# A change to a kernel

A Trainium2 kernel in Tile for eight cores. Each change is traced through the code before it is run; then its result is given, and at the end why.

## The inputs

From the reference program:

~~~python
kernel_name = 'mk_adj_preln_d1_adj_r2_a31870'
_drawn_inputs = setup_float32
def setup_float32(seed: int=0):
    np.random.seed(seed)
    _w = jnp.asarray
    def _rec_inputs():
        import jax
        import jax.numpy as jnp
        _gk = jax.random.key(0)
        x = -0.001547 + 1.001 * jax.random.normal(jax.random.fold_in(_gk, 1), (1354, 64), jnp.float32)
        _w = (1.0 + jnp.arange(1354, dtype=jnp.float32)) ** (-0.5)
        _w = _w / _w.mean()
        _pij = jnp.clip(0.0118168 * _w[:, None] * _w[None, :], 0.0, 1.0)
        _a = jax.random.uniform(jax.random.fold_in(_gk, 2), (1354, 1354)) < _pij
        _a = jnp.logical_or(_a, jnp.eye(1354, dtype=bool))
        _af = _a.astype(jnp.float32)
        _af = _af * jax.random.uniform(jax.random.fold_in(_gk, 3), (1354, 1354), jnp.float32, 0.05, 1)
        adj = _af
        return (x, adj)
    x, adj = _rec_inputs()
    def _L0_gnn_setup():
        import jax, jax.numpy as jnp
        import numpy as np
        def _laplacian(A):
            d = jnp.sum(A, axis=-1)
            dinv = 1.0 / jnp.sqrt(d)
            return A * dinv[:, None] * dinv[None, :]
        def _poly(A, theta):
            t = jax.nn.sigmoid(theta)
            N = A.shape[-1]
            P = jnp.eye(N, dtype=A.dtype)
            seg = P
            for i in range(theta.shape[0]):
                seg = seg @ A
                P = P + seg * t[i]
            return P
        key = jax.random.key(0)
        k1, k2, k3, k4 = jax.random.split(key, 4)
        N, DIN, DOUT, K_CHEB = (2048, 64, 64, 2)
        return {'x': jax.random.normal(k1, (N, DIN), dtype=jnp.float32), 'A': jax.random.uniform(k2, (N, N), dtype=jnp.float32), 'theta': jax.random.normal(k3, (K_CHEB,), dtype=jnp.float32), 'W': jax.random.normal(k4, (DOUT, DIN), dtype=jnp.float32) / np.float32(np.sqrt(DIN)), 'b': jnp.zeros((DOUT,), dtype=jnp.float32), 'k': 4}
    _L0_gnn_all = _L0_gnn_setup()
    _L0_gnn_in = {k: v for k, v in _L0_gnn_all.items() if k in ('theta', 'W', 'b')}
    del _L0_gnn_all
    return {'x': x, 'adj': adj, 'L0_gnn_theta': _L0_gnn_in['theta'], 'L0_gnn_W': _L0_gnn_in['W'], 'L0_gnn_b': _L0_gnn_in['b']}
def setup_float32(seed=0):
    import zlib
    import numpy as np
    out = dict(_drawn_inputs(seed))
    spreads = {'L0_gnn_b': (0.0, 0.1)}
    factors = {'L0_gnn_theta': 64.0}
    for name, (base, spread) in spreads.items():
        noise = np.random.default_rng([zlib.crc32(name.encode()), seed]).standard_normal(out[name].shape)
        drawn = base * np.exp(spread * noise) if base else spread * noise
        out[name] = jnp.asarray(drawn.astype(out[name].dtype))
    for name, factor in factors.items():
        out[name] = (out[name] * factor).astype(out[name].dtype)
    return out
def setup_inputs():
    return {k: jnp.asarray(v).astype(jnp.bfloat16) for k, v in setup_float32(0).items()}
~~~

## The kernel

This version passes the check below.

~~~python
import numpy as np
import ml_dtypes
import concourse.bass as bass
from concourse import mybir
F32 = mybir.dt.float32
BF = mybir.dt.bfloat16
AL = mybir.AluOpType
AF = mybir.ActivationFunctionType
AX = mybir.AxisListType
N = 1354
NT = 11
B2 = 1018
KP = [128] * 8 + [112] * 3
BC = [512, 512, 330]
ZO = [0, 512, 1024, 1258]
ZW = [512, 512, 234, 96]
NEG = -(1.0 - 2.0 ** -22)
SWD = [256, 256, 224]
def input_shard_spec():
    return {}
def kernel(tc, ins, outs):
    nc = tc.nc
    x, A, theta, W, b = (ins[k] for k in ("x", "adj", "L0_gnn_theta", "L0_gnn_W", "L0_gnn_b"))
    out = outs[0]
    bf = ml_dtypes.bfloat16
    ident_tab = nc.inline_tensor(np.eye(128, dtype=np.float32).astype(bf), name="ident_tab")
    e2 = np.zeros((42, 98 + 336), np.float32)
    for i in range(42):
        e2[i, 98 + 112 * (i // 14) + i % 14] = 1.0
    e2_tab = nc.inline_tensor(e2.astype(bf), name="e2_tab")
    with tc.sbuf_pool(name="sb", bufs=1) as sb, tc.psum_pool(name="ps", bufs=1) as ps, tc.manual_schedule():
        def T(shape, dt, name):
            return sb.tile(shape, dt, name=name)
        def bank(name, tag, dt=F32):
            return ps.tile([128, 512 if dt == F32 else 1024], dt, name=name, tag=tag)
        pid = nc.sync.partition_id()
        Ac1 = T([128, N], BF, "Ac1")
        T2f = T([128, N], BF, "T2f")
        At = [T([128, NT, BC[i]], BF, f"At{i}") for i in range(3)]
        IB = T([128, 128], BF, "IB")
        E2 = T([106, 224], BF, "E2")
        SW = T([106, 106], F32, "SW")
        th = T([128, 2], BF, "th")
        t = T([128, 2], F32, "t")
        bb = T([128, 64], BF, "bb")
        Wn = T([64, 64], BF, "Wn")
        xo = T([128, 2, 64], BF, "xo")
        zl = T([128, 128], BF, "zl")
        on = T([128, 128], BF, "on")
        zr = T([128, 512], BF, "zr")
        KD = T([128, NT], F32, "KD")
        V2 = T([128, NT], BF, "V2")
        Q2 = T([128, 3, 2], BF, "Q2")
        QA = T([128, 8, 2], BF, "QA")
        qb2 = T([106, 736], F32, "qb2")
        g = T([128, NT, 64], BF, "g")
        YG1 = T([128, 8, 64], BF, "YG1")
        YG2 = T([112, 3, 64], BF, "YG2")
        own_d = T([128, 2], F32, "own_d")
        d1h = T([128, 3], F32, "d1h")
        eps = T([128, 1], F32, "eps")
        d2s = T([106, 1], F32, "d2s")
        dum = T([128, 1], F32, "dum")
        jnk = T([128, N], BF, "jnk")
        jnk2 = T([42, N], BF, "jnk2")
        qb = T([128, N], F32, "qb")
        Z1 = T([128, N], F32, "Z1")
        Z2 = T([106, 736], F32, "Z2")
        def own1(src, c0, c1, i=None):
            i = pid if i is None else i
            return src[0:1024, c0:c1].rearrange("(p c) d -> p c d", c=8)[:, bass.ds(i, 1), :].rearrange(
                "p c d -> p (c d)")
        def own2(src, c0, c1, i=None):
            i = pid if i is None else i
            v = src[B2:N, c0:c1].rearrange("(t c p) d -> t c p d", t=3, c=8)
            return v[:, bass.ds(i, 1), :, :].rearrange("t c p d -> t (c p) d")
        def ktile(ap, s):
            if s < 8:
                return ap[:, 0:1024].rearrange("p (a c) -> p c a", c=8)[:, s, :]
            return ap[:, B2 + 112 * (s - 8):B2 + 112 * (s - 7)]
        hist = []
        def dma(depth, out_, in_, eng=None):
            i = (eng or nc.sync).dma_start(out=out_, in_=in_)
            if depth and len(hist) >= depth:
                tc.add_manual_dep(i.ins, hist[-depth].ins.name, mybir.DependencyInfo(
                    mybir.DependencyClass.Sync, mybir.DependencyReason.DATA), reason="pace loads")
            hist.append(i)
        def load(depth, s0, s1, i, eng=None):
            p = KP[s0]
            c0, c1 = 512 * i, 512 * i + BC[i]
            if s0 < 8:
                src = A[0:1024, c0:c1].rearrange("(a c) d -> a c d", c=8)[:, s0:s1, :]
            else:
                r = B2 + 112 * (s0 - 8)
                src = A[r:r + 112 * (s1 - s0), c0:c1].rearrange("(s a) d -> a s d", a=112)
            dma(depth, At[i][0:p, s0:s1, :], src, eng)
        nc.vector.memset(T2f[32:64, :], 0.0)
        nc.vector.memset(d2s[:], 0.0)
        nc.vector.memset(own_d[:], 1.0)
        nc.gpsimd.memset(zl[:], 0.0)
        nc.gpsimd.memset(zr[:], 0.0)
        nc.gpsimd.memset(KD[:, 8:NT], 1.0)
        nc.gpsimd.memset(eps[:], 1e-5)
        nc.gpsimd.memset(dum[:], 1.0)
        nc.vector.memset(Z2[:], 0.0)
        nc.vector.memset(qb2[:], 0.0)
        nc.vector.memset(SW[:], 0.0)
        nc.vector.memset(E2[:], 0.0)
        nc.vector.memset(on[:], 1.0)
        pidv = nc.vector.partition_id()
        pidg = nc.gpsimd.partition_id()
        nc.gpsimd.dma_start(out=xo[:, 0, :], in_=own1(x, 0, 64, pidg))
        nc.gpsimd.dma_start(out=xo[0:42, 1, :], in_=own2(x, 0, 64, pidg))
        with tc.collective(replica_groups=[list(range(8))], sems=7,
                           shared_outs=[KD[:], V2[:], Q2[:], QA[:], g[:], YG1[:], YG2[:]]) as cc:
            sem = cc.sems
            def gather(i, o1, o2, K1, K2, K):
                i1 = cc.remote_dma_broadcast_einops(K1, o1, remote_sem=sem[i], repeat="R p f -> S p R f")
                i2 = cc.remote_dma_broadcast_einops(K2, o2, remote_sem=sem[i],
                                                    repeat="R (t p) f -> S (R p) t f", sizes={"p": 14})
                cc.wait_inc(sem[i], i1 + i2, acquire=[K[:]])
            nc.gpsimd.dma_start(out=Wn[:], in_=W[:, :])
            dma(0, th[:], theta[:].unsqueeze(0).broadcast_to([128, 2]), nc.scalar)
            dma(0, IB[:], ident_tab[:, :], nc.scalar)
            dma(0, Ac1[:, 0:1024], own1(A, 0, 1024))
            dma(0, T2f[0:42, :], own2(A, 0, N))
            dma(0, Ac1[:, 1024:N], own1(A, 1024, N))
            load(0, 0, 2, 0)
            dma(0, T2f[64:106, 0:1020], own2(A, 4, 1024))
            for s in range(2, NT):
                load(5 if s < 7 else 6, s, s + 1, 0)
                if s == 6:
                    dma(6, T2f[64:106, B2:1242], own2(A, 1130, N))
            for s0, s1 in ((0, 1), (1, 2), (2, 3), (3, 4), (4, 5), (5, 6), (6, 8), (8, 10), (10, 11)):
                load(6, s0, s1, 1)
            for s0, s1 in ((0, 2), (2, 4), (4, 6), (6, 8), (8, 10), (10, 11)):
                load(5, s0, s1, 2)
            U1 = [bank(f"U1_{i}", f"u1_{i}") for i in range(3)]
            U2 = [bank(f"U2_{i}", f"u2_{i}") for i in range(3)]
            for u, w in ((U1[0], 512), (U2[0], 256), (U1[1], 512), (U2[1], 256), (U2[2], 256), (U1[2], 512)):
                nc.tensor.matmul(u[:, 0:w], zl[:], zr[:, 0:w], start=True, stop=True, skip_group_check=True)
            def warm(n, w=512, i=2):
                for _ in range(n):
                    nc.tensor.matmul(U1[i][:, 0:w], zl[:], zr[:, 0:w], start=True, stop=True, skip_group_check=True)
            warm(2)
            warm(1, 256)
            nc.scalar.activation(t[:], th[:], AF.Sigmoid)
            nc.scalar.sqrt(dum[:], dum[:])
            AT = T([128, NT, 170], BF, "AT")
            pA = bank("pA0", "A", BF)
            pB = bank("pB0", "B", BF)
            def rowsum(j, src, acc):
                nc.vector.tensor_scalar(out=j, in0=src, scalar1=1.0, scalar2=0.0, op0=AL.mult, op1=AL.add,
                                        accum_out=acc)
            stt = T([128, 2, 6], F32, "stt")
            mv = T([128, 2, 2], F32, "mv")
            rs = T([128, 2], F32, "rs")
            hh = T([128, 2, 64], BF, "hh")
            hT = T([128, 256], BF, "hT")
            WT = T([128, 64], BF, "WT")
            go = T([128, 2, 64], BF, "go")
            xb = T([128, 2, 64], F32, "xb")
            PO = [128, 42]
            nc.vector.memset(hT[:], 0.0)
            nc.vector.memset(WT[:], 0.0)
            rowsum(jnk[:, 0:512], Ac1[:, 0:512], d1h[:, 0:1])
            nc.scalar.activation(jnk[:, 512:1024], Ac1[:, 512:1024], AF.Identity, accum_out=d1h[:, 2:3])
            nc.scalar.activation(jnk[:, 1024:N], Ac1[:, 1024:N], AF.Identity, accum_out=d1h[:, 1:2])
            rowsum(jnk2[:], T2f[0:42, :], own_d[0:42, 1:2])
            nc.vector.scalar_tensor_tensor(out=own_d[:, 0:1], in0=d1h[:, 0:1], scalar=d1h[:, 1:2], in1=d1h[:, 2:3],
                                           op0=AL.add, op1=AL.add)
            gather(0, own_d[:, 0:1], own_d[0:42, 1:2], KD[:, 0:8].unsqueeze(2), KD[0:112, 8:NT].unsqueeze(2), KD)
            for r in range(2):
                nc.vector.bn_stats(out=stt[0:PO[r], r, :], in_=xo[0:PO[r], r, :])
            for r in range(2):
                nc.vector.bn_aggr(out=mv[0:PO[r], r, :], in_=stt[0:PO[r], r, :])
            for r, eng in ((0, nc.vector), (1, nc.gpsimd)):
                p = PO[r]
                eng.tensor_scalar(out=hh[0:p, r, :], in0=xo[0:p, r, :], scalar1=mv[0:p, r, 0:1], scalar2=0.0,
                                  op0=AL.subtract, op1=AL.max)
            nc.gpsimd.dma_start(out=d2s[64:106, :], in_=own_d[0:42, 1:2])
            for s in range(8):
                nc.tensor.transpose(pA[:, s * 128:(s + 1) * 128], ktile(Ac1[:], s), IB[:])
            for s in range(NT):
                nc.tensor.transpose(pB[0:KP[s], s * 42:(s + 1) * 42], ktile(T2f[0:42, :], s), IB[0:42, 0:42])
            for s in range(8, NT):
                nc.tensor.transpose(pB[0:112, 462 + (s - 8) * 128:462 + (s - 7) * 128], ktile(Ac1[:], s), IB[:])
            def pre1(i):
                nc.scalar.activation(U1[i][:, 0:ZW[i]], Ac1[:, ZO[i]:ZO[i] + ZW[i]], AF.Identity, scale=t[:, 0:1])
            def pre2(i):
                if i < 2:
                    nc.scalar.activation(
                        U2[i][0:106, 0:256].rearrange("p (a c) -> p a c", c=4),
                        T2f[0:106, 512 * i:512 * i + 512].rearrange("p (a c) -> p a c", c=8)[:, :, 0:4],
                        AF.Identity, scale=t[0:106, 0:1])
                else:
                    nc.scalar.activation(U2[i][0:106, 0:224], T2f[0:106, B2:1242], AF.Identity, scale=t[0:106, 0:1])
            nc.scalar.copy(AT[:, 0:4, 42:170], pA[:, 0:512].rearrange("p (s c) -> p s c", c=128))
            nc.scalar.copy(AT[:, 4:8, 42:170], pA[:, 512:1024].rearrange("p (s c) -> p s c", c=128))
            nc.vector.tensor_copy(AT[:, 0:8, 0:42], pB[:, 0:336].rearrange("p (s c) -> p s c", c=42))
            nc.vector.tensor_copy(AT[0:112, 8:NT, 0:42], pB[0:112, 336:462].rearrange("p (s c) -> p s c", c=42))
            nc.scalar.copy(AT[0:112, 8:NT, 42:170], pB[0:112, 462:846].rearrange("p (s c) -> p s c", c=128))
            nc.gpsimd.memset(AT[0:6, 8, :], 0.0)
            for o, a, c in ((0, 0, 0), (64, 168, 56)):
                nc.gpsimd.dma_start(out=E2[o:o + 42, c:c + 168], in_=e2_tab[:, bass.ds(98 + a - pidg * 14, 168)])
            def diag(i):
                lo, hi = 64 * i, 64 * i + 64
                v = U1[i][:].rearrange("p (a c) -> p a c", c=8)[lo:hi, :, bass.ds(pidv, 1)].rearrange(
                    "p a c -> p (a c)")
                nc.vector.scalar_tensor_tensor(out=v, in0=IB[lo:hi, lo:hi], scalar=own_d[lo:hi, 0:1], in1=v,
                                               op0=AL.mult, op1=AL.add)
            rdo = T([128, 2], F32, "rdo")
            sd = T([128, 2], F32, "sd")
            al = T([128, 2], F32, "al")
            ga = T([128, 2], F32, "ga")
            warm(2)
            pf = bank("pf", "A", BF)
            nc.tensor.transpose(pf[0:64, 0:128], hh[:, 0, :], IB[:])
            nc.tensor.transpose(pf[0:64, 128:170], hh[0:42, 1, :], IB[0:42, 0:42])
            nc.tensor.transpose(pf[0:64, 192:256], Wn[:], IB[0:64, 0:64])
            warm(2)
            def matvec(V, nm, tag):
                s_ = bank(nm, tag)
                for c, o in ((0, 42), (1, 0)):
                    for s in range(NT):
                        p = KP[s]
                        nc.tensor.matmul(s_[:, c:c + 1], AT[0:p, s, o:o + 128], V[0:p, s:s + 1],
                                         start=(s == 0), stop=(s == NT - 1))
                return s_
            L = T([128, NT, 170], BF, "L")
            rd = T([128, NT], F32, "rd")
            rdt = T([128, NT], F32, "rdt")
            V1 = T([128, NT], BF, "V1")
            def lscale(s, eng, two=False):
                p = KP[s]
                if two:
                    eng.tensor_scalar(out=L[0:p, s, :], in0=AT[0:p, s, :], scalar1=rd[0:p, s:s + 1],
                                      scalar2=t[0:p, 1:2], op0=AL.mult, op1=AL.mult)
                elif eng is nc.scalar:
                    nc.scalar.activation(L[0:p, s, :], AT[0:p, s, :], AF.Identity, scale=rdt[0:p, s:s + 1])
                else:
                    eng.tensor_scalar_mul(L[0:p, s, :], AT[0:p, s, :], rdt[0:p, s:s + 1])
            def main1(i, ks):
                for s in ks:
                    nc.tensor.matmul(U1[i][:, 0:ZW[i]], L[0:KP[s], s, 42:170],
                                     At[min(i, 2)][0:KP[s], s, ZO[i] - 512 * min(i, 2):ZO[i] - 512 * min(i, 2) + ZW[i]],
                                     start=False, stop=(s == NT - 1), skip_group_check=True)
            def main2(i, ks):
                for s in ks:
                    p = KP[s]
                    kw = dict(start=False, stop=(s == NT - 1), skip_group_check=True)
                    if i < 2:
                        v = At[i][0:p, s, :].rearrange("p (a c) -> p a c", c=8)
                        nc.tensor.matmul(U2[i][0:42, 0:256], L[0:p, s, 0:42], v[:, :, 0:4], **kw)
                        nc.tensor.matmul(U2[i][64:106, 0:256], L[0:p, s, 0:42], v[:, :, 4:8], **kw)
                    else:
                        nc.tensor.matmul(U2[i][0:42, 6:168], L[0:p, s, 0:42], At[2][0:p, s, 0:162], **kw)
                        nc.tensor.matmul(U2[i][64:106, 56:224], L[0:p, s, 0:42], At[2][0:p, s, 162:330], **kw)
            nc.vector.reciprocal(rd[:], KD[:])
            lscale(0, nc.vector, True)
            lscale(1, nc.vector, True)
            nc.vector.tensor_scalar_mul(rdt[:], rd[:], t[:, 1:2])
            nc.scalar.sqrt(V1[:], rd[:])
            pre1(0)
            mv1 = matvec(V1, "mv1", "B")
            nc.vector.reciprocal(rdo[:], own_d[:])
            for s, e in ((2, 0), (3, 1), (4, 0), (5, 0)):
                lscale(s, nc.scalar if e else nc.vector)
            main1(0, range(0, 6))
            Vo = T([128, 2], BF, "Vo")
            be = T([128, 2], F32, "be")
            nc.vector.tensor_mul(Vo[:], mv1[:, 0:2], rdo[:])
            gather(1, Vo[:, 0:1], Vo[0:42, 1:2], V2[:, 0:8].unsqueeze(2), V2[0:112, 8:NT].unsqueeze(2), V2)
            nc.gpsimd.tensor_copy(SW[0:42, 64:106], IB[0:42, 0:42])
            nc.gpsimd.tensor_copy(SW[64:106, 0:42], IB[64:106, 64:106])
            nc.gpsimd.dma_start(out=bb[:], in_=b[:].unsqueeze(0).broadcast_to([128, 64]))
            for s, e in ((6, 1), (7, 0), (8, 0), (9, 1), (10, 0)):
                lscale(s, nc.scalar if e else nc.vector)
            nc.scalar.sqrt(sd[:], own_d[:])
            nc.scalar.copy(hT[0:64, 0:170], pf[0:64, 0:170])
            nc.scalar.copy(WT[0:64, :], pf[0:64, 192:256])
            nc.vector.tensor_scalar_mul(ga[:], sd[:], t[:, 0:1])
            nc.vector.tensor_scalar_mul(al[:], sd[:], t[:, 1:2])
            nc.vector.tensor_mul(be[:], mv1[:, 0:2], ga[:])
            nc.vector.tensor_add(be[:], be[:], own_d[:])
            pre2(0)
            for r in range(2):
                nc.scalar.activation(rs[0:PO[r], r:r + 1], mv[0:PO[r], r, 1:2], AF.Sqrt, bias=eps[0:PO[r], :])
            nc.vector.tensor_copy(d2s[0:42, :], own_d[0:42, 1:2])
            mv2 = matvec(V2, "mv2", "A")
            wv = T([128, 2], F32, "wv")
            qo = T([128, 2], F32, "qo")
            Qo = T([128, 2, 2], BF, "Qo")
            for r in range(2):
                nc.scalar.activation(wv[:, r:r + 1], mv2[:, r:r + 1], AF.Sqrt, scale=al[:, r:r + 1],
                                     bias=be[:, r:r + 1])
            with nc.allow_low_precision("high part of a two-part value"):
                nc.vector.reciprocal(Qo[:, :, 0], wv[:])
            nc.vector.reciprocal(qo[:], wv[:])
            nc.vector.tensor_sub(Qo[:, :, 1], qo[:], Qo[:, :, 0])
            inc = cc.remote_dma_broadcast_einops(QA[:], Qo[:, 0, :], remote_sem=sem[2], repeat="R p f -> S p R f")
            cc.wait_inc(sem[2], inc, acquire=[QA[:]])
            inc = cc.remote_dma_broadcast_einops(Q2[0:112, :, :], Qo[0:42, 1, :], remote_sem=sem[6],
                                                 repeat="R (t p) f -> S (R p) t f", sizes={"p": 14})
            cc.wait_inc(sem[6], inc, acquire=[Q2[:]])
            for r in range(2):
                nc.vector.reciprocal(rs[0:PO[r], r:r + 1], rs[0:PO[r], r:r + 1])
            pre2(1)
            pre1(1)
            pg = bank("pg", "B")
            nc.tensor.matmul(pg[:, 0:64], hT[:, 0:128], WT[:], start=True, stop=True)
            nc.tensor.matmul(pg[:, 64:128], hT[:, 128:256], WT[:], start=True, stop=True)
            nc.scalar.activation(go[:, 0, :], pg[:, 0:64], AF.Identity, scale=rs[:, 0:1])
            nc.scalar.activation(go[0:42, 1, :], pg[0:42, 64:128], AF.Identity, scale=rs[0:42, 1:2])
            main1(0, range(6, NT))
            diag(1)
            pre2(2)
            nc.vector.scalar_tensor_tensor(out=U2[2][0:106, 0:224], in0=E2[:], scalar=d2s[:], in1=U2[2][0:106, 0:224],
                                           op0=AL.mult, op1=AL.add)
            diag(0)
            def qcopy(i, pq):
                nc.scalar.copy(qb[:, 512 * i:512 * i + BC[i]], pq[:, 0:BC[i]])
                c0 = 256 * i
                if i < 2:
                    v = qb[:, 512 * i:512 * i + 512].rearrange("p (a c) -> p a c", c=8)
                    for lo, c in ((0, 0), (64, 4)):
                        nc.gpsimd.tensor_copy(qb2[lo:lo + 42, c0:c0 + 256].rearrange("p (a c) -> p a c", c=4),
                                              v[lo:lo + 42, :, c:c + 4])
                else:
                    nc.gpsimd.tensor_copy(qb2[0:42, c0 + 6:c0 + 168], qb[0:42, 1024:1186])
                    nc.gpsimd.tensor_copy(qb2[64:106, c0 + 56:c0 + 224], qb[64:106, 1186:N])
            def expand01():
                pq = [bank("pq0", "A"), bank("pq1", "B")]
                for s in range(8):
                    for h in range(2):
                        for i in range(2):
                            r = slice(64 * i, 64 * i + 64)
                            nc.tensor.matmul(pq[i][:].rearrange("p (a c) -> p c a", c=8)[:, s, :],
                                             QA[r, s, h:h + 1].broadcast_to([64, 128]), IB[r, r],
                                             start=(h == 0), stop=(h == 1))
                return pq
            def expand2(tag):
                pq = bank("pq2", tag)
                for s in range(8, NT):
                    a = 6 if s == 8 else 0
                    c = B2 + 112 * (s - 8) + a - 1024
                    for h in range(2):
                        nc.tensor.matmul(pq[:, c:c + 112 - a], Q2[0:112, s - 8, h:h + 1].broadcast_to([112, 128]),
                                         IB[0:112, a:112], start=(h == 0), stop=(h == 1))
                return pq
            m1 = T([128, 4, 8], F32, "m1")
            m2 = T([106, 3, 8], F32, "m2")
            c2 = T([106, 16], F32, "c2")
            f1 = T([128, 8], F32, "f1")
            f2 = T([106, 8], F32, "f2")
            def zmul1(i):
                c0, c1 = ZO[i], ZO[i] + ZW[i]
                nc.vector.tensor_mul(Z1[:, c0:c1], U1[i][:, 0:ZW[i]], qb[:, c0:c1])
            def zmax1(i):
                nc.vector.max(out=m1[:, i, :], in_=Z1[:, ZO[i]:ZO[i] + ZW[i]])
            def zmul2(i):
                c0, w = 256 * i, SWD[i]
                nc.vector.tensor_mul(Z2[:, c0:c0 + w], U2[i][0:106, 0:w], qb2[:, c0:c0 + w])
            def zmax2(i):
                nc.vector.max(out=m2[:, i, :], in_=Z2[:, 256 * i:256 * i + SWD[i]])
            M1 = T([128, N], BF, "M1")
            M2 = T([106, 736], BF, "M2")
            MT1 = T([128, NT, 128], BF, "MT1")
            MT2 = T([128, 6, 106], BF, "MT2")
            R2 = T([106, 736], BF, "R2")
            D2 = T([106, 106], BF, "D2")
            R1 = T([128, 336], BF, "R1")
            S1 = T([128, 336], BF, "S1")
            D1 = T([128, 128], BF, "D1")
            nf1 = T([128, 1], F32, "nf1")
            nf2 = T([106, 1], F32, "nf2")
            def mask(Mt, Zt, f, c0, c1):
                nc.vector.scalar_tensor_tensor(out=Mt[:, c0:c1], in0=Zt[:, c0:c1], scalar=f[:, 3:4],
                                               in1=Zt[:, c0:c1], op0=AL.is_ge, op1=AL.mult)
            main2(0, range(0, NT))
            pq = expand01()
            qcopy(0, pq[0])
            qcopy(1, pq[1])
            gather(3, go[:, 0, :], go[0:42, 1, :], g[:, 0:8, :], g[0:112, 8:NT, :], g)
            zmul1(0)
            zmul2(0)
            zmax1(0)
            zmax2(0)
            main2(1, range(0, NT))
            pq2 = expand2("A")
            qcopy(2, pq2)
            U1.append(bank("U1_3", "u2_0"))
            zmul2(1)
            zmax2(1)
            main1(1, range(0, 4))
            pre1(2)
            pre1(3)
            nc.gpsimd.memset(g[0:6, 8, :], 0.0)
            nc.gpsimd.tensor_tensor(out=xb[:, 0, :], in0=xo[:, 0, :], in1=bb[:], op=AL.add)
            nc.gpsimd.tensor_tensor(out=xb[0:42, 1, :], in0=xo[0:42, 1, :], in1=bb[0:42], op=AL.add)
            main2(2, range(NT))
            zmul2(2)
            zmax2(2)
            nc.vector.max(out=c2[:, 0:8], in_=m2[:].rearrange("p a b -> p (a b)"))
            main1(1, range(4, 9))
            s_ = bank("sw", "B")
            nc.tensor.matmul(s_[0:106, 0:8], SW[:], c2[:, 0:8], start=True, stop=True)
            main1(1, range(9, NT))
            nc.vector.tensor_copy(c2[:, 8:16], s_[0:106, 0:8])
            nc.vector.max(out=f2[:], in_=c2[:])
            zmul1(1)
            nc.gpsimd.tensor_scalar_mul(nf2[:], f2[:, 3:4], NEG)
            nc.gpsimd.tensor_scalar(out=D2[:], in0=IB[0:106, 0:106], scalar1=f2[:, 3:4], scalar2=0.5, op0=AL.mult,
                                    op1=AL.mult)
            nc.scalar.activation(R2[:], Z2[:], AF.Relu, bias=nf2[:])
            nc.scalar.activation(M2[:], Z2[:], AF.Sign, bias=nf2[:])
            zmax1(1)
            def rs_trans(pm, k0, ks, X, S, D, n):
                q = len(ks)
                o = pm[:, 0:q * 128].rearrange("p (s c) -> p s c", c=128)[:, :, 0:n]
                nc.tensor.matmul(o, on[0:n, :], D[:].unsqueeze(1).broadcast_to([n, q, n]), start=True, stop=False,
                                 skip_group_check=True)
                for j, (a, b, p) in enumerate(ks):
                    nc.tensor.matmul(o[0:p, j, :], a, IB[0:n, 0:n], start=False, stop=False, skip_group_check=True)
                for j, (a, b, p) in enumerate(ks):
                    nc.tensor.matmul(o[0:p, j, :], b, D[:], start=False, stop=True, skip_group_check=True)
            def mtrans2():
                for lo, hi, tag in ((0, 4, "u2_1"), (4, 6, "u2_2")):
                    pm = bank(f"pm2_{lo}", tag)
                    ks = []
                    for k in range(lo, hi):
                        if k < 4:
                            v = [X[:, 0:512].rearrange("p (a c) -> p c a", c=4)[:, k, :] for X in (R2, M2)]
                        else:
                            v = [X[:, 512 + 112 * (k - 4):624 + 112 * (k - 4)] for X in (R2, M2)]
                        ks.append((v[0], v[1], 128 if k < 4 else 112))
                    rs_trans(pm, lo, ks, R2, M2, D2, 106)
                    p = 128 if lo == 0 else 112
                    nc.scalar.copy(MT2[0:p, lo:hi, :],
                                   pm[0:p, 0:(hi - lo) * 128].rearrange("p (s c) -> p s c", c=128)[:, :, 0:106])
            main1(2, range(0, NT))
            main1(3, range(0, NT))
            zmul1(2)
            zmax1(2)
            mtrans2()
            zmul1(3)
            zmax1(3)
            nc.vector.max(out=f1[:], in_=m1[:].rearrange("p a b -> p (a b)"))
            def mask1(k0, k1):
                if k0 == 8:
                    nc.vector.scalar_tensor_tensor(out=M1[:, 1024:N], in0=Z1[:, 1024:N], scalar=f1[:, 3:4],
                                                   in1=Z1[:, 1024:N], op0=AL.is_ge, op1=AL.mult)
                    return
                z = Z1[:, 0:1024].rearrange("p (a c) -> p a c", c=8)[:, :, k0:k1]
                m = M1[:, 0:1024].rearrange("p (a c) -> p a c", c=8)[:, :, k0:k1]
                nc.vector.scalar_tensor_tensor(out=m, in0=z, scalar=f1[:, 3:4], in1=z, op0=AL.is_ge, op1=AL.mult)
            def mtrans1(tag, ss, eng):
                pm = bank(f"pm1_{ss[0]}", tag, BF)
                for k, s in enumerate(ss):
                    nc.tensor.transpose(pm[0:KP[s], k * 128:(k + 1) * 128], ktile(M1[:], s), IB[:])
                p = KP[ss[0]]
                d, v = MT1[0:p, ss[0]:ss[-1] + 1, :], pm[0:p, 0:len(ss) * 128].rearrange("p (s c) -> p s c", c=128)
                if eng is nc.scalar:
                    nc.scalar.copy(d, v)
                else:
                    nc.vector.tensor_copy(d, v)
            y1 = bank("y1", "B")
            y2 = bank("y2", "u1_2")
            prods = [(k, o, k + (4 if o else 0)) for k in range(4) for o in (0, 64)]
            prods += [(4, 0, 8), (4, 64, 9), (5, 0, 9), (5, 64, 10)]
            yo1 = T([128, 64], BF, "yo1")
            yo2 = T([42, 64], BF, "yo2")
            yt2 = T([42, 64], F32, "yt2")
            first1 = [True]
            def ymm1(ss, last=False):
                for s in ss:
                    nc.tensor.matmul(y1[:, 0:64], MT1[0:KP[s], s, :], g[0:KP[s], s, :], start=first1[0],
                                     stop=(last and s == ss[-1]))
                    first1[0] = False
            nc.gpsimd.tensor_scalar_mul(nf1[:], f1[:, 3:4], NEG)
            nc.gpsimd.tensor_scalar(out=D1[:], in0=IB[:], scalar1=f1[:, 3:4], scalar2=0.5, op0=AL.mult, op1=AL.mult)
            mask1(0, 4)
            mask1(4, 7)
            mask1(7, 8)
            nc.scalar.activation(R1[:], Z1[:, B2:N], AF.Relu, bias=nf1[:])
            nc.scalar.activation(S1[:], Z1[:, B2:N], AF.Sign, bias=nf1[:])
            wp = bank("wp", "u1_1")
            for w in (512, 512, 256):
                nc.tensor.matmul(wp[:, 0:w], zl[:], zr[:, 0:w], start=True, stop=True, skip_group_check=True)
            for k, (c, o, s) in enumerate(prods):
                nc.tensor.matmul(y2[0:42, 0:64], MT2[0:KP[s], c, o:o + 42], g[0:KP[s], s, :], start=(k == 0),
                                 stop=(k == len(prods) - 1))
            nc.scalar.activation(yt2[:], y2[0:42, 0:64], AF.Identity, scale=qo[0:42, 1:2])
            nc.gpsimd.tensor_tensor(out=yo2[:], in0=yt2[:], in1=xb[0:42, 1, :], op=AL.add)
            i2 = cc.remote_dma_broadcast_einops(YG2[:], yo2[:], remote_sem=sem[4],
                                                repeat="R (t p) f -> S (R p) t f", sizes={"p": 14})
            mtrans1("A", (0, 1, 2, 3), nc.vector)
            pm = bank("pm1_8", "u1_0")
            rs_trans(pm, 8, [(R1[:, 112 * k:112 * k + 112], S1[:, 112 * k:112 * k + 112], 112) for k in range(3)],
                     R1, S1, D1, 128)
            nc.scalar.copy(MT1[0:112, 8:NT, :], pm[0:112, 0:384].rearrange("p (s c) -> p s c", c=128))
            mtrans1("u1_1", (4, 5, 6), nc.vector)
            mtrans1("u2_0", (7,), nc.scalar)
            ymm1((0, 1, 2, 3, 8, 9, 10))
            ymm1((4, 5, 6))
            ymm1((7,), True)
            nc.vector.scalar_tensor_tensor(out=yo1[:], in0=y1[:, 0:64], scalar=qo[:, 0:1], in1=xb[:, 0, :],
                                           op0=AL.mult, op1=AL.add)
            i1 = cc.remote_dma_broadcast_einops(YG1[:], yo1[:], remote_sem=sem[5], repeat="R p f -> S p R f")
            cc.wait_inc(sem[4], i2, acquire=[YG2[:]])
            cc.wait_inc(sem[5], i1, acquire=[YG1[:]])
        nc.scalar.dma_start(out=out[1130:N, :].rearrange("(t p) d -> p t d", p=112), in_=YG2[:, 1:3, :])
        nc.scalar.dma_start(out=out[1024:1130, :], in_=YG2[6:112, 0, :])
        nc.sync.dma_start(out=out[0:1024, :].rearrange("(p c) d -> p c d", c=8), in_=YG1[:])
~~~

## The check

Each version is built for the chip and then run in the instruction-level simulator with its race detector on. The run must end, and the outputs must be finite and agree with the reference within bounds. A version can fail by a data race, a semaphore race, a deadlock, NaN or inf, wrong values, a read of memory that it has not written, or a refusal by the build. The simulator fills memory that was never written with NaN and refuses most reads of bytes that still belong to an earlier tile. Tile gives a tile its slot at its first write; tiles of one tag take their slots in the order in which the code first writes them, while other ready work may be reordered; a deadlock over slots is found when the kernel is built. The race detector takes semaphore waits and drains, with what follows from them, as order. Queue order serves between TensorE's matmuls and transposes, except in the row-tile case below; on another engine it does not order a compute instruction's write after an earlier compute instruction's read, whatever the distance. It also counts as data races, when nothing orders them, two engines on one PSUM bank and 32-partition quadrant, reads included; two matmuls from different row tiles of one tiling mode into one bank and quadrant; and two Pool instructions in which different Q7 cores both read or both write the same 16 partitions, the cores being counted from each operand's start partition. A wait on an engine's compute instruction covers its earlier compute instructions. Most reads of SBUF or PSUM bytes last written under another tensor's name are refused, padding included.

## Change 1, to the kernel above

~~~diff
--- before.py
+++ after.py
@@ -128,8 +128,8 @@
             load(0, 0, 2, 0)
             dma(0, T2f[64:106, 0:1020], own2(A, 4, 1024))
             for s in range(2, NT):
-                load(5 if s < 7 else 6, s, s + 1, 0)
-                if s == 6:
+                load(5 if s < 8 else 6, s, s + 1, 0)
+                if s == 3:
                     dma(6, T2f[64:106, B2:1242], own2(A, 1130, N))
             for s0, s1 in ((0, 1), (1, 2), (2, 3), (3, 4), (4, 5), (5, 6), (6, 8), (8, 10), (10, 11)):
                 load(6, s0, s1, 1)
@@ -183,8 +183,9 @@
                 nc.tensor.transpose(pA[:, s * 128:(s + 1) * 128], ktile(Ac1[:], s), IB[:])
             for s in range(NT):
                 nc.tensor.transpose(pB[0:KP[s], s * 42:(s + 1) * 42], ktile(T2f[0:42, :], s), IB[0:42, 0:42])
+            pC = bank("pC0", "u1_2", BF)
             for s in range(8, NT):
-                nc.tensor.transpose(pB[0:112, 462 + (s - 8) * 128:462 + (s - 7) * 128], ktile(Ac1[:], s), IB[:])
+                nc.tensor.transpose(pC[0:112, (s - 8) * 128:(s - 7) * 128], ktile(Ac1[:], s), IB[:])
             def pre1(i):
                 nc.scalar.activation(U1[i][:, 0:ZW[i]], Ac1[:, ZO[i]:ZO[i] + ZW[i]], AF.Identity, scale=t[:, 0:1])
             def pre2(i):
@@ -198,8 +199,10 @@
             nc.scalar.copy(AT[:, 0:4, 42:170], pA[:, 0:512].rearrange("p (s c) -> p s c", c=128))
             nc.scalar.copy(AT[:, 4:8, 42:170], pA[:, 512:1024].rearrange("p (s c) -> p s c", c=128))
             nc.vector.tensor_copy(AT[:, 0:8, 0:42], pB[:, 0:336].rearrange("p (s c) -> p s c", c=42))
+            rd = T([128, NT], F32, "rd")
+            nc.vector.reciprocal(rd[:], KD[:])
             nc.vector.tensor_copy(AT[0:112, 8:NT, 0:42], pB[0:112, 336:462].rearrange("p (s c) -> p s c", c=42))
-            nc.scalar.copy(AT[0:112, 8:NT, 42:170], pB[0:112, 462:846].rearrange("p (s c) -> p s c", c=128))
+            nc.scalar.copy(AT[0:112, 8:NT, 42:170], pC[0:112, 0:384].rearrange("p (s c) -> p s c", c=128))
             nc.gpsimd.memset(AT[0:6, 8, :], 0.0)
             for o, a, c in ((0, 0, 0), (64, 168, 56)):
                 nc.gpsimd.dma_start(out=E2[o:o + 42, c:c + 168], in_=e2_tab[:, bass.ds(98 + a - pidg * 14, 168)])
@@ -213,12 +216,13 @@
             sd = T([128, 2], F32, "sd")
             al = T([128, 2], F32, "al")
             ga = T([128, 2], F32, "ga")
-            warm(2)
+            warm(2, i=1)
             pf = bank("pf", "A", BF)
             nc.tensor.transpose(pf[0:64, 0:128], hh[:, 0, :], IB[:])
             nc.tensor.transpose(pf[0:64, 128:170], hh[0:42, 1, :], IB[0:42, 0:42])
             nc.tensor.transpose(pf[0:64, 192:256], Wn[:], IB[0:64, 0:64])
-            warm(2)
+            U1[2] = bank("U1_2b", "u1_2")
+            warm(1)
             def matvec(V, nm, tag):
                 s_ = bank(nm, tag)
                 for c, o in ((0, 42), (1, 0)):
@@ -228,7 +232,6 @@
                                          start=(s == 0), stop=(s == NT - 1))
                 return s_
             L = T([128, NT, 170], BF, "L")
-            rd = T([128, NT], F32, "rd")
             rdt = T([128, NT], F32, "rdt")
             V1 = T([128, NT], BF, "V1")
             def lscale(s, eng, two=False):
@@ -256,7 +259,6 @@
                     else:
                         nc.tensor.matmul(U2[i][0:42, 6:168], L[0:p, s, 0:42], At[2][0:p, s, 0:162], **kw)
                         nc.tensor.matmul(U2[i][64:106, 56:224], L[0:p, s, 0:42], At[2][0:p, s, 162:330], **kw)
-            nc.vector.reciprocal(rd[:], KD[:])
             lscale(0, nc.vector, True)
             lscale(1, nc.vector, True)
             nc.vector.tensor_scalar_mul(rdt[:], rd[:], t[:, 1:2])
@@ -266,7 +268,7 @@
             nc.vector.reciprocal(rdo[:], own_d[:])
             for s, e in ((2, 0), (3, 1), (4, 0), (5, 0)):
                 lscale(s, nc.scalar if e else nc.vector)
-            main1(0, range(0, 6))
+            main1(0, range(0, 7))
             Vo = T([128, 2], BF, "Vo")
             be = T([128, 2], F32, "be")
             nc.vector.tensor_mul(Vo[:], mv1[:, 0:2], rdo[:])
@@ -312,7 +314,7 @@
             nc.tensor.matmul(pg[:, 64:128], hT[:, 128:256], WT[:], start=True, stop=True)
             nc.scalar.activation(go[:, 0, :], pg[:, 0:64], AF.Identity, scale=rs[:, 0:1])
             nc.scalar.activation(go[0:42, 1, :], pg[0:42, 64:128], AF.Identity, scale=rs[0:42, 1:2])
-            main1(0, range(6, NT))
+            main1(0, range(7, NT))
             diag(1)
             pre2(2)
             nc.vector.scalar_tensor_tensor(out=U2[2][0:106, 0:224], in0=E2[:], scalar=d2s[:], in1=U2[2][0:106, 0:224],
@@ -381,7 +383,6 @@
             pq = expand01()
             qcopy(0, pq[0])
             qcopy(1, pq[1])
-            gather(3, go[:, 0, :], go[0:42, 1, :], g[:, 0:8, :], g[0:112, 8:NT, :], g)
             zmul1(0)
             zmul2(0)
             zmax1(0)
@@ -389,15 +390,16 @@
             main2(1, range(0, NT))
             pq2 = expand2("A")
             qcopy(2, pq2)
+            gather(3, go[:, 0, :], go[0:42, 1, :], g[:, 0:8, :], g[0:112, 8:NT, :], g)
             U1.append(bank("U1_3", "u2_0"))
             zmul2(1)
             zmax2(1)
             main1(1, range(0, 4))
             pre1(2)
             pre1(3)
-            nc.gpsimd.memset(g[0:6, 8, :], 0.0)
             nc.gpsimd.tensor_tensor(out=xb[:, 0, :], in0=xo[:, 0, :], in1=bb[:], op=AL.add)
             nc.gpsimd.tensor_tensor(out=xb[0:42, 1, :], in0=xo[0:42, 1, :], in1=bb[0:42], op=AL.add)
+            nc.gpsimd.memset(g[0:6, 8, :], 0.0)
             main2(2, range(NT))
             zmul2(2)
             zmax2(2)
@@ -415,15 +417,19 @@
             nc.scalar.activation(R2[:], Z2[:], AF.Relu, bias=nf2[:])
             nc.scalar.activation(M2[:], Z2[:], AF.Sign, bias=nf2[:])
             zmax1(1)
-            def rs_trans(pm, k0, ks, X, S, D, n):
+            def rs_trans(pm, k0, ks, X, S, D, n, part=None):
                 q = len(ks)
                 o = pm[:, 0:q * 128].rearrange("p (s c) -> p s c", c=128)[:, :, 0:n]
-                nc.tensor.matmul(o, on[0:n, :], D[:].unsqueeze(1).broadcast_to([n, q, n]), start=True, stop=False,
-                                 skip_group_check=True)
+                if part in (None, 0):
+                    nc.tensor.matmul(o, on[0:n, :], D[:].unsqueeze(1).broadcast_to([n, q, n]), start=True, stop=False,
+                                     skip_group_check=True)
                 for j, (a, b, p) in enumerate(ks):
-                    nc.tensor.matmul(o[0:p, j, :], a, IB[0:n, 0:n], start=False, stop=False, skip_group_check=True)
+                    if part in (None, 1):
+                        nc.tensor.matmul(o[0:p, j, :], a, IB[0:n, 0:n], start=False, stop=False,
+                                         skip_group_check=True)
                 for j, (a, b, p) in enumerate(ks):
-                    nc.tensor.matmul(o[0:p, j, :], b, D[:], start=False, stop=True, skip_group_check=True)
+                    if part in (None, 2):
+                        nc.tensor.matmul(o[0:p, j, :], b, D[:], start=False, stop=True, skip_group_check=True)
             def mtrans2():
                 for lo, hi, tag in ((0, 4, "u2_1"), (4, 6, "u2_2")):
                     pm = bank(f"pm2_{lo}", tag)
@@ -441,9 +447,9 @@
             main1(2, range(0, NT))
             main1(3, range(0, NT))
             zmul1(2)
-            zmax1(2)
             mtrans2()
             zmul1(3)
+            zmax1(2)
             zmax1(3)
             nc.vector.max(out=f1[:], in_=m1[:].rearrange("p a b -> p (a b)"))
             def mask1(k0, k1):
@@ -485,7 +491,7 @@
             nc.scalar.activation(R1[:], Z1[:, B2:N], AF.Relu, bias=nf1[:])
             nc.scalar.activation(S1[:], Z1[:, B2:N], AF.Sign, bias=nf1[:])
             wp = bank("wp", "u1_1")
-            for w in (512, 512, 256):
+            for w in (512,):
                 nc.tensor.matmul(wp[:, 0:w], zl[:], zr[:, 0:w], start=True, stop=True, skip_group_check=True)
             for k, (c, o, s) in enumerate(prods):
                 nc.tensor.matmul(y2[0:42, 0:64], MT2[0:KP[s], c, o:o + 42], g[0:KP[s], s, :], start=(k == 0),
@@ -494,10 +500,12 @@
             nc.gpsimd.tensor_tensor(out=yo2[:], in0=yt2[:], in1=xb[0:42, 1, :], op=AL.add)
             i2 = cc.remote_dma_broadcast_einops(YG2[:], yo2[:], remote_sem=sem[4],
                                                 repeat="R (t p) f -> S (R p) t f", sizes={"p": 14})
+            pm = bank("pm1_8", "u1_0")
+            kc = [(R1[:, 112 * k:112 * k + 112], S1[:, 112 * k:112 * k + 112], 112) for k in range(3)]
+            rs_trans(pm, 8, kc, R1, S1, D1, 128, 0)
             mtrans1("A", (0, 1, 2, 3), nc.vector)
-            pm = bank("pm1_8", "u1_0")
-            rs_trans(pm, 8, [(R1[:, 112 * k:112 * k + 112], S1[:, 112 * k:112 * k + 112], 112) for k in range(3)],
-                     R1, S1, D1, 128)
+            rs_trans(pm, 8, kc, R1, S1, D1, 128, 1)
+            rs_trans(pm, 8, kc, R1, S1, D1, 128, 2)
             nc.scalar.copy(MT1[0:112, 8:NT, :], pm[0:112, 0:384].rearrange("p (s c) -> p s c", c=128))
             mtrans1("u1_1", (4, 5, 6), nc.vector)
             mtrans1("u2_0", (7,), nc.scalar)
~~~

### Trace

1. The hunks, in order.
 (a) Load pacing: the `s = 7` load goes from depth 6 to depth 5, and the `T2f[64:106, B2:1242]` DMA moves from after `s == 6` to after `s == 3`.
 (b) New tile `pC`, tag `u1_2`, BF, takes the three transposes of `Ac1` that went to `pB[0:112, 462:846]`.
 (c) `rd` and `reciprocal(rd, KD)` move up between two vector copies; the scalar copy into `AT[0:112, 8:NT, 42:170]` reads `pC`.
 (d) The first `warm(2)` goes to `U1[1]`; `U1[2]` is rebound to `U1_2b`, tag `u1_2`; the second becomes `warm(1)`.
 (e) The old `rd` tile and reciprocal lines are removed.
 (f) `main1(0, range(0, 6))` becomes `range(0, 7)`, and its second half becomes `range(7, NT)`; both touch `L`, `At0`, `U1[0]`.
 (g) `gather(3, ...)` moves after `qcopy(2, pq2)`; `memset(g[0:6, 8, :])` moves after the two `xb` adds.
 (h) `rs_trans` gains `part`.
 (i) `zmax1(2)` moves after `zmul1(3)`.
 (j) `wp` keeps one warm matmul.
 (k) `pm1_8` is opened earlier and its three parts are issued separately around `mtrans1("A", ...)`.

2. Hunk (a). By index, `hist` holds th 0, IB 1, Ac1 2, T2f 3, Ac1 tail 4, load(0,2) 5, T2f upper 6. Load 2 is index 7 and waits for 2; load 3 is index 8 and waits for 3; the moved DMA is index 9 and waits for `hist[-6]`, index 3. Load 4, index 10, waits for 5.
 Does the moved DMA lose order against index 6, which writes `T2f[64:106, 0:1020]`? Columns 1018 and 1019 are written by both, but program order is unchanged and the tile dependency on that overlap remains. All these waits name earlier DMAs, so no cycle arises. Closed.

3. Hunk (b), slot chain of `u1_2`. The tiles in first-write order are `U1_2` (zero matmul, warm), `pC0`, `U1_2b`, then `y2`. `U1_2` has no access after `warm(1, 256)`, which precedes `pC`, until the list is rebound. The width is 1024 BF, which is 2 KiB, one bank; tags A, B, three u1 and three u2 make eight banks.
 The copy reads `pC[0:112, 0:384]`. Transposes `s = 8, 9, 10` write columns 0:128, 128:256 and 256:384 on 112 partitions, so every byte read is written. Each run is 128 two-byte elements starting on a 4-byte boundary, the form the Trainium skill's PSUM page says lands correctly.

4. Hunk (d). Does `U1_2b` have set bits when `pre1(2)` seeds it? The PSUM page says that a 2-byte transpose clears the bank's bits. `warm(1)` then issues a `start=True` matmul over `U1[2][:, 0:512]` with a 128-column `zl`, which writes zero and sets every column. The later `pre1(2)` and `main1(2)` with `start=False` touch columns 0:234, so accumulation holds. `U1[1]` in `warm(2, i=1)` is still zero then; `pre1(1)` comes later in code. `pre1` and `main1` look up `U1[i]` at call time, after the rebinding.
 Is there a cycle? The TensorE `warm(1)` waits for the scalar copy out of `pC`, which waits for transposes already earlier on TensorE. Closed.

5. Hunks (c) and (e). `nc.vector.reciprocal(rd[:], KD[:])` now sits ahead of a vector copy and waits for gather 0. What gather 0 sends is `own_d`, whose vector writers (`rowsum` and the `scalar_tensor_tensor`) are earlier on that queue; `bn_aggr`, which the gpsimd `hh` needs, is earlier too. Nothing that feeds the gather stands behind the reciprocal. All of `KD` is written: memset of columns 8:NT, and the gather of 0:8 and `[0:112, 8:NT]`. `rd` is defined before `lscale` is called. Closed.

6. Hunk (f). `main1` reads `L[0:KP[s], s, 42:170]` as the stationary operand. Which `s` of `L` are written when `main1(0, range(0, 7))` is issued?
 Writers before it: `lscale(0, nc.vector, True)`, `lscale(1, nc.vector, True)`, then `for s, e in ((2, 0), (3, 1), (4, 0), (5, 0))`. That gives 0, 1, 2, 3, 4, 5.
 Trip `s = 0` reads `L[:, 0]`, written. Trip `s = 5` reads `L[:, 5]`, written by vector. Trip `s = 6` reads `L[0:128, 6, 42:170]`.
 The writer of slice 6 is `for s, e in ((6, 1), (7, 0), ...)`, which stands after `gather(1, ...)`, the two `SW` copies and the `bb` DMA. The diff does not alter that loop.

7. Could anything else have written slice 6? `L = T([128, NT, 170], BF, "L")` has one name and one slot in a `bufs=1` pool; no memset of `L` exists, and `lscale` is its only writer. Each `lscale` call touches a single `s`, so slice 6 is untouched.
 Could the scheduler move `lscale(6)` before it? The block runs under `tc.manual_schedule()`, and Tile derives dependencies from program order. A read before a write in the code is a write-after-read edge, so the scalar `lscale(6)` is held until the matmul has read. Reordering would break that edge rather than repair it. The edge also means no data race on those bytes.
 The read is therefore certain on every schedule: 128 columns of `L` at `s = 6`, never written, NaN-filled. The second half, `range(7, NT)`, never revisits slice 6.

8. Consequence: the NaN enters `U1[0]` over all 512 columns and would flow to `Z1`, `m1`, `f1` and the output. The cause, and the event met first, is the read of unwritten bytes.

9. Hunk (g). `go` is written before `expand01`, and the moved gather still precedes its consumers `y2` and `ymm1`. The memset of `g[0:6, 8, :]` remains after the gather's `acquire=[g[:]]`. It uses `sem[3]` only. Closed.

10. Hunks (h) and (k). The part 0 matmul opens `pm1_8` with `start=True`; parts 1 and 2 accumulate with `start=False` in the same bank. Between them `mtrans1("A", ...)` transposes into another bank, so the bits of `u1_0` survive. `D1` is written by gpsimd before part 0, `R1` and `S1` by scalar before part 1. `U1[0]`'s last reader is `zmul1(0)`. `mtrans2` calls with `part=None`, which issues all three. Closed.

11. Hunks (i) and (j). `zmax1(2)` reads `Z1` columns 1024:1258 after `zmul1(2)` and before the `f1` max. `wp` only warms. Both close.

12. Weighing. All the places but one close. Hunk (f) reads `L[:, 6, 42:170]` at its seventh trip before `lscale(6)` is issued, on every schedule and with no earlier writer. The forecast is a failure by reading memory never written, with NaN in the output as its later trace.

Verdict before the run: it reads memory that it has not written, or goes out of bounds (chance of passing: 3 in 100).

### Result

The version read memory that it had not written, or went out of bounds.

~~~text
concourse.bass_interp.WorkerFailure: Worker process crashed during simulation: 1 (exit code 1), 2 (exit code 1), 3 (exit code 1), 4 (exit code 1), 5 (exit code 1), 6 (exit code 1), 7 (exit code 1), 8 (exit code 1)
Worker 1 raised RuntimeError: Attempt to read data for sbuf tensor L_283 (id: 54) accessed memory that's uninitialized
(The other workers' errors are in this exception's `raised`, and on stderr.)
~~~

## Trying a fix

Step 6 found this fault: the message's sbuf tensor L_283 is the tile `L`, and the uninitialized bytes are its slice 6, which `main1(0, range(0, 7))` reads before `lscale(6)` has written it. The repair must scale slice 6 ahead of that call and keep the seven-trip range.

~~~diff
--- before.py
+++ after.py
@@ -267,5 +267,5 @@
             mv1 = matvec(V1, "mv1", "B")
             nc.vector.reciprocal(rdo[:], own_d[:])
-            for s, e in ((2, 0), (3, 1), (4, 0), (5, 0)):
+            for s, e in ((2, 0), (3, 1), (4, 0), (5, 0), (6, 1)):
                 lscale(s, nc.scalar if e else nc.vector)
             main1(0, range(0, 7))
@@ -277,5 +277,5 @@
             nc.gpsimd.tensor_copy(SW[64:106, 0:42], IB[64:106, 64:106])
             nc.gpsimd.dma_start(out=bb[:], in_=b[:].unsqueeze(0).broadcast_to([128, 64]))
-            for s, e in ((6, 1), (7, 0), (8, 0), (9, 1), (10, 0)):
+            for s, e in ((7, 0), (8, 0), (9, 1), (10, 0)):
                 lscale(s, nc.scalar if e else nc.vector)
             nc.scalar.sqrt(sd[:], own_d[:])
~~~

Slices 0 to 6 of `L` are now written before the first `main1(0, ...)`, and 7 to 10 before the second, each once. The scalar `lscale(6)` needs only `AT` and `rdt`, both produced earlier, so no cycle arises, and no space is added. What remains is a fault that the crash hid, in the `u1_2` chain, the moved gather or the split `rs_trans`; a recount of their waits and bits finds none, so passing is likely. Chance of passing: 91 in 100.

The patched version passed the check.

The run confirms that slice 6 is written in time once `(6, 1)` stands in the first loop; it was in the simulator, not on a chip. "the uninitialized bytes are its slice 6" is read from the code, since the message gives only the tensor. The patch cures the fault and gives up nothing: ScalarE still scales slices 3, 6 and 9 in that order. The other hunks passed together, so none is proven alone.

## Why change 1 failed

Tile orders accesses by the program order of the code, so a write that the code issues later is held behind the read and cannot supply it. Before the change, `range(0, 6)` stopped at slice 5 and `range(6, NT)` came after the second loop. A chip would be harmed too (not run): by the code the matmul would multiply whatever bytes SBUF held there, and the wrong sum would stay in `U1[0]`.

The trace in hindsight. The forecast was right. Steps 6 and 7 decided it, and both hold. Step 8's spread of NaN to the output was not reached, since the read itself was refused. The patched version keeps every hunk, the widened range of (f) included; its pass supports what steps 2 to 5 and 9 to 11 closed, in the simulator only.

To carry over. When a loop over slices is widened or split at a new index, list the slices written before it in code order and compare that list with every slice that its trips now read, because Tile holds a later write behind the read instead of moving it forward.
